# A change to a kernel

A Trainium2 kernel in Tile for eight cores. Each change is traced through the code before it is run; then its result is given, and at the end why.

## The inputs

From the reference program:

~~~python
kernel_name = 'mk_prb_d1_jaxref_r8_197b30'
_drawn_inputs = setup_float32
def setup_float32(seed: int=0):
    np.random.seed(seed)
    _w = jnp.asarray
    def _L0_attn_setup():
        import jax, jax.numpy as jnp
        import numpy as np
        import math
        HIDDEN = 128
        HEADS = 16
        HEAD_DIM = HIDDEN // HEADS
        key = jax.random.key(0)
        ks = jax.random.split(key, 7)
        B, S = (2, 256)
        scale = 1.0 / math.sqrt(HIDDEN)
        return {'x': jax.random.normal(ks[0], (B, S, HIDDEN), dtype=jnp.float32), 'Wq': jax.random.normal(ks[1], (HIDDEN, HIDDEN), dtype=jnp.float32) * scale, 'Wk': jax.random.normal(ks[2], (HIDDEN, HIDDEN), dtype=jnp.float32) * scale, 'Wv': jax.random.normal(ks[3], (HIDDEN, HIDDEN), dtype=jnp.float32) * scale, 'Wo': jax.random.normal(ks[4], (HIDDEN, HIDDEN), dtype=jnp.float32) * scale, 'quantum_phase': jax.random.normal(ks[5], (HEADS, HEAD_DIM), dtype=jnp.float32), 'quantum_amplitude': jnp.ones((HEADS, HEAD_DIM), dtype=jnp.float32)}
    _L0_attn_in = _L0_attn_setup()
    def _L0_ffn_setup():
        import jax, jax.numpy as jnp
        import numpy as np
        TOP_K = 2
        key = jax.random.key(0)
        k1, k2, k3, k4 = jax.random.split(key, 4)
        B, S, H, F, E = (2, 256, 128, 352, 8)
        hidden_states = jax.random.normal(k1, (B, S, H), dtype=jnp.float32)
        wqkv = jax.random.normal(k2, (3 * E, H), dtype=jnp.float32) * 0.02
        w1 = jax.random.normal(k3, (E, 2 * F, H), dtype=jnp.float32) * 0.02
        w2 = jax.random.normal(k4, (E, H, F), dtype=jnp.float32) * 0.02
        return {'hidden_states': hidden_states, 'wqkv': wqkv, 'w1': w1, 'w2': w2}
    _L0_ffn_in = _L0_ffn_setup()
    _d = {'L0_attn_x': _L0_attn_in['x'], 'L0_attn_Wq': _L0_attn_in['Wq'], 'L0_attn_Wk': _L0_attn_in['Wk'], 'L0_attn_Wv': _L0_attn_in['Wv'], 'L0_attn_Wo': _L0_attn_in['Wo'], 'L0_attn_quantum_phase': _L0_attn_in['quantum_phase'], 'L0_attn_quantum_amplitude': _L0_attn_in['quantum_amplitude'], 'L0_ffn_wqkv': _L0_ffn_in['wqkv'], 'L0_ffn_w1': _L0_ffn_in['w1'], 'L0_ffn_w2': _L0_ffn_in['w2']}
    _x0 = _d['L0_attn_x']
    _d['L0_attn_x'] = jax.random.normal(jax.random.fold_in(jax.random.key(0), 1), (1, 2048, 128), dtype=_x0.dtype)
    del _x0
    return _d
def setup_float32(seed=0):
    import zlib
    import numpy as np
    out = dict(_drawn_inputs(seed))
    spreads = {'L0_attn_quantum_amplitude': (1.0, 0.6)}
    factors = {'L0_attn_Wq': 3.564,
     'L0_attn_Wk': 3.18,
     'L0_attn_quantum_phase': 3.175,
     'L0_ffn_wqkv': 8.0,
     'L0_ffn_w1': 8.0,
     'L0_ffn_w2': 8.0}
    for name, (base, spread) in spreads.items():
        noise = np.random.default_rng([zlib.crc32(name.encode()), seed]).standard_normal(out[name].shape)
        drawn = base * np.exp(spread * noise) if base else spread * noise
        out[name] = jnp.asarray(drawn.astype(out[name].dtype))
    for name, factor in factors.items():
        out[name] = (out[name] * factor).astype(out[name].dtype)
    return out
def setup_inputs():
    return {k: jnp.asarray(v).astype(jnp.bfloat16) for k, v in setup_float32(0).items()}
~~~

## The kernel

This version passes the check below.

~~~python
import contextlib
import math
import numpy as np
import ml_dtypes
import concourse.bass as bass
import concourse.tile as tile
from concourse import mybir
F32 = mybir.dt.float32
F16 = mybir.dt.float16
BF = mybir.dt.bfloat16
I32 = mybir.dt.int32
OP = mybir.AluOpType
AF = mybir.ActivationFunctionType
AX = mybir.AxisListType
CORES = ("core_a", "core_b", "hbm")
ALL = [list(range(8))]
S = 2048
T = 16
OFF = 72.0
MS = 64.0
def input_shard_spec():
    return {
        "L0_attn_Wq": (None, CORES),
        "L0_attn_Wk": (None, CORES),
        "L0_attn_Wv": (None, CORES),
        "L0_attn_quantum_phase": (CORES, None),
        "L0_attn_quantum_amplitude": (CORES, None),
        "L0_ffn_w1": (CORES, None, None),
        "L0_ffn_w2": (CORES, None, None),
    }
NB, NP = 8, 8
def bc(ap, axis, n):
    a = ap.unsqueeze(axis)
    shape = list(a.shape)
    shape[axis] = n
    return a.to_broadcast(shape)
def kernel(tc: tile.TileContext, ins: dict, outs: list) -> None:
    nc = tc.nc
    x = ins["L0_attn_x"]
    out = outs[0]
    w1, w2, wqkv = ins["L0_ffn_w1"], ins["L0_ffn_w2"], ins["L0_ffn_wqkv"]
    Wo = ins["L0_attn_Wo"]
    tok = (np.arange(128)[:, None] * T + np.arange(T)[None, :]).astype(np.float64)
    ang = 2 * np.pi * tok / S
    sel_np = np.zeros((128, 36))
    for g in range(4):
        for d in range(9):
            sel_np[32 * g + d, 9 * (g % 2) + d] = 2.0 ** -14 if d < 8 else 1.0
            sel_np[32 * g + d, 18 + 9 * (g % 2) + d] = 1.0
    tri_np = np.broadcast_to(np.tril(np.ones((8, 8)), -1).reshape(1, 64), (128, 64))
    c32_np = np.concatenate([np.cos(ang), np.sin(ang), np.eye(128), tri_np], 1).astype(np.float32)
    sh = np.zeros((128, 128))
    sh[(np.arange(128) + 1) % 128, np.arange(128)] = 1.0
    c16_np = np.concatenate([
        np.eye(128).astype(ml_dtypes.bfloat16).view(np.uint16),
        (np.eye(128) - 1.0 / 128).astype(ml_dtypes.bfloat16).view(np.uint16),
        np.eye(128).astype(np.float16).view(np.uint16),
        sh.astype(np.float16).view(np.uint16),
        sel_np.astype(ml_dtypes.bfloat16).view(np.uint16)], 1).view(ml_dtypes.bfloat16)
    d32 = nc.inline_tensor(c32_np, name="c_f32")
    d16 = nc.inline_tensor(c16_np, name="c_b16")
    ET = mybir.EngineType
    with contextlib.ExitStack() as es:
        P = es.enter_context(tc.sbuf_pool(name="main", bufs=1))
        WK = es.enter_context(tc.sbuf_pool(name="work", bufs=2))
        PS = es.enter_context(tc.psum_pool(name="psS", bufs=2))
        PA = es.enter_context(tc.psum_pool(name="psA", bufs=1))
        PM = es.enter_context(tc.psum_pool(name="psM", bufs=1))
        PF = es.enter_context(tc.psum_pool(name="psF", bufs=2))
        es.enter_context(tc.manual_schedule(engines={ET.PE, ET.Activation, ET.DVE, ET.SP, ET.Pool}))
        def misc(shape, dt):
            return PM.tile(shape, dt, name="m", tag="m")
        def fbank(shape, dt):
            return PF.tile(shape, dt, name="f", tag="f")
        def warm(n, dst=None):
            if dst is None:
                dst = fbank([128, 512], F32)[:]
            while n > 0:
                w = min(n, 512)
                nc.tensor.matmul(dst[:, 0:w], lhsT=c16[:, 0:128], rhs=(xs[:, 0:4, :].rearrange("p t c -> p (t c)"))[:, 0:w], start=True, stop=True)
                n -= w
        acc = PA.tile([128, 2, 256], F32, name="acc")
        acc2 = acc[:].rearrange("p b c -> p (b c)")
        xs = P.tile([128, T, 128], BF, name="xs")
        xv = x.rearrange("o (p t) h -> (o p) t h", t=T)
        ph = P.tile([128, 16], BF, name="ph")
        am = P.tile([128, 16], BF, name="am")
        c16 = P.tile([128, 548], BF, name="c16")
        c32 = P.tile([128, 224], F32, name="c32")
        wn = P.tile([128, 3, 16], BF, name="wn")
        nc.scalar.dma_start(out=c16[:, 0:256], in_=d16[:, 0:256])
        nc.gpsimd.dma_start(out=ph[:], in_=ins["L0_attn_quantum_phase"].rearrange("h d -> (h d)").partition_broadcast(128))
        nc.scalar.dma_start(out=am[:], in_=ins["L0_attn_quantum_amplitude"].rearrange("h d -> (h d)").partition_broadcast(128))
        nc.scalar.preload_act_table(AF.Sin)
        for q in range(4):
            nc.sync.dma_start(out=xs[:, 4 * q:4 * q + 4, :], in_=xv[:, 4 * q:4 * q + 4, :])
        for i, n in enumerate(("q", "k", "v")):
            nc.gpsimd.dma_start(out=wn[:, i, :], in_=ins["L0_attn_W" + n][:, :])
        nc.sync.dma_start(out=c16[:, 256:548], in_=d16[:, 256:548])
        nc.sync.dma_start(out=c32[:], in_=d32[:])
        w1n = P.tile([88, 8, 128], BF, name="w1n")
        w2n = P.tile([128, 352], BF, name="w2n")
        nc.sync.dma_start(out=w1n[:], in_=w1[0, :, :].rearrange("(c p) h -> p c h", p=88))
        nc.sync.dma_start(out=w2n[:], in_=w2[0, :, :])
        wr = P.tile([24, 128], BF, name="wr")
        nc.sync.dma_start(out=wr[:], in_=wqkv[:, :])
        wo = P.tile([128, 128], BF, name="wo")
        nc.sync.dma_start(out=wo[:], in_=Wo[:, :])
        pid = nc.sync.partition_id()
        xo = P.tile([128, 2, 128], BF, name="xo")
        nc.sync.dma_start(out=xo[:], in_=xv[:, bass.ds(pid * 2, 2), :])
        idb, cmat, idh, shm = c16[:, 0:128], c16[:, 128:256], c16[:, 256:384].bitcast(F16), c16[:, 384:512].bitcast(F16)
        cs = c32[:, 0:32].rearrange("p (a t) -> p a t", a=2)
        sel, sel1 = c16[:, 512:530], c16[:, 530:548]
        idf, tri = c32[:, 32:160], c32[:, 160:224].rearrange("p (a b) -> p a b", a=8)
        KN = P.tile([128, T, 2, 32], F16, name="KN")
        QN = P.tile([128, T, 2, 2, 32], F16, name="QN")
        V = P.tile([128, T, 2, 32], F16, name="V")
        KS = P.tile([128, 2, 2, 32], F16, name="KS")
        WS = P.tile([128, 1088], BF, name="WS")
        U32 = mybir.dt.uint32
        flat = lambda t: t[:].rearrange("p t h d -> p (t h d)").bitcast(U32)
        nc.vector.memset(flat(KN), 0)
        nc.vector.memset(KN[:, :, :, 0:1], MS)
        nc.vector.memset(QN[:].rearrange("p t r h d -> p (t r h d)").bitcast(U32), 0)
        nc.vector.memset(KS[:].rearrange("p h g d -> p (h g d)").bitcast(U32), 0)
        avg = P.tile([128, 1], BF, name="avg")
        nc.gpsimd.memset(avg[:], 1.0 / 128)
        eps = P.tile([128, 1], F32, name="eps")
        nc.gpsimd.memset(eps[:], 1e-5)
        tix = P.tile([128, T, 2], I32, name="tix")
        nc.gpsimd.iota(tix[:], pattern=[[1, T], [0, 2]], base=0, channel_multiplier=0)
        nc.gpsimd.memset(flat(V), 0)
        nc.gpsimd.memset(V[:, :, :, 8:9], 2.0 ** -14)
        nc.gpsimd.memset(WS[96:128, 960:1088], 0.0)
        KB = P.tile([128, 2, T // 2, 128], F16, name="KB")
        nc.gpsimd.memset(KB[:].rearrange("p g j c -> p (g j c)").bitcast(U32), 0)
        KST = P.tile([128, 2, 128], F16, name="KST")
        nc.gpsimd.memset(KST[:].rearrange("p h c -> p (h c)").bitcast(U32), 0)
        mo = P.tile([128, 4, 16], F32, name="mo")
        RND = 1.5 * 2.0 ** 23
        nc.vector.tensor_scalar(mo[:, 0, :], ph[:], 1.0 / (2 * math.pi), 0.25, OP.mult, OP.add)
        nc.vector.tensor_scalar(mo[:, 1, :], mo[:, 0, :], RND, -RND, OP.add, OP.add)
        nc.vector.tensor_tensor(mo[:, 2, :], mo[:, 0, :], mo[:, 1, :], OP.subtract)
        nc.scalar.activation(mo[:, 3, :], mo[:, 2, :], AF.Sin, scale=6.283185)
        nc.scalar.preload_act_table(AF.Sqrt)
        xT = P.tile([128, T, 128], BF, name="xT")
        xc2 = P.tile([128, T, 128], BF, name="xc2")
        kz = KN[:].rearrange("p t h d -> p (t h d)")
        for _ in range(4):
            nc.tensor.matmul(acc2, lhsT=kz[:, 0:128], rhs=kz[:, 0:512], start=True, stop=True)
        def xq(q):
            pt = (misc if q == 2 else fbank)([128, 4, 128], BF)
            for t in range(4):
                nc.tensor.transpose(pt[:, t, :], xs[:, 4 * q + t, :], idb)
            nc.vector.tensor_copy(xT[:, 4 * q:4 * q + 4, :], pt[:])
        def center(q):
            c = acc2 if q == 2 else PS.tile([128, 512], F32, name="cq", tag="s")[:]
            nc.tensor.matmul(c, lhsT=cmat, rhs=xT[:, 4 * q:4 * q + 4, :].rearrange("p t c -> p (t c)"), start=True, stop=True)
            nc.scalar.activation(xc2[:, 4 * q:4 * q + 4, :].rearrange("p t c -> p (t c)"), c, AF.Square)
        mod2 = P.tile([128, 2, 16], F32, name="mod2")
        wc = P.tile([128, 48], F16, name="wc")
        pj = []
        def proj(u):
            pj.append(fbank([128, 8, 64], F32))
            for t in range(8):
                nc.tensor.matmul(pj[u][:, t, 0:48], lhsT=xT[:, 8 * u + t, :], rhs=wc[:], start=True, stop=True)
        xq(0)
        xq(1)
        xq(2)
        for i, c in enumerate((8.0 ** -0.25, 2.0 ** -0.5)):
            nc.vector.scalar_tensor_tensor(mod2[:, i, :], mo[:, 3, :], c, am[:], OP.mult, OP.mult)
        center(0)
        center(1)
        psw = misc([128, 3, 16], F32)
        nc.tensor.matmul(psw[:].rearrange("p a b -> p (a b)"), lhsT=cmat, rhs=wn[:].rearrange("p a b -> p (a b)"), start=True, stop=True)
        nc.vector.tensor_tensor(wc[:, 0:32].rearrange("p (a b) -> p a b", a=2), psw[:, 0:2, :], bc(mod2[:, 0, :], 1, 2), OP.mult)
        nc.vector.tensor_tensor(wc[:, 32:48], psw[:, 2, :], mod2[:, 1, :], OP.mult)
        xq(3)
        center(2)
        proj(0)
        center(3)
        proj(1)
        pvar = misc([128, T], F32)
        for t in range(T):
            nc.tensor.matmul(pvar[:, t:t + 1], lhsT=xc2[:, t, :], rhs=avg[:], start=True, stop=True)
        wt = PS.tile([128, 2, 1024], BF, name="wt", tag="s")
        for c in range(8):
            nc.tensor.transpose(wt[:, 0, 88 * c:88 * c + 88], w1n[:, c, :], idb[0:88, 0:88])
        for c in range(3):
            n = 96 if c == 2 else 128
            nc.tensor.transpose(wt[0:n, 1, 128 * c:128 * c + 128], w2n[:, 128 * c:128 * c + n], idb)
        warm(2560, acc2)
        n2 = P.tile([128, T, 2], F32, name="n2")
        nm = P.tile([128, 2], F32, name="nm")
        oh = P.tile([128, T, 2], F32, name="oh")
        sd = P.tile([128, T], F32, name="sd")
        rs = P.tile([128, T], F32, name="rs")
        ab = P.tile([128, 2, T], F32, name="ab")
        kv = P.tile([128, T, 32], F32, name="kv")
        ks = P.tile([128, T, 2, 8], F32, name="ks")
        kr = P.tile([128, 2, 8], F32, name="kr")
        oa = P.tile([128, 2, 2, T], F32, name="oa")
        ar = P.tile([128, 2, 2], F32, name="ar")
        for u in range(2):
            nc.vector.tensor_reduce(n2[:, 8 * u:8 * u + 8], pj[u][:, :, 16:32].rearrange("p t (h d) -> p t h d", h=2), AX.X, OP.max, apply_absolute_value=True)
        nc.vector.scalar_tensor_tensor(n2[:].bitcast(I32), n2[:].bitcast(I32), -16, tix[:], OP.bitwise_and, OP.bitwise_or)
        nc.vector.tensor_reduce(nm[:], n2[:].rearrange("p t h -> p h t"), AX.X, OP.max)
        for u in range(2):
            nc.scalar.copy(kv[:, 8 * u:8 * u + 8, :], pj[u][:, :, 16:48])
            if u == 0:
                nc.scalar.activation(sd[:], pvar[:], AF.Sqrt, bias=eps[:])
        nc.scalar.preload_act_table(AF.Exp)
        nc.vector.tensor_tensor(oh[:], n2[:], bc(nm[:], 1, T), OP.is_equal)
        nc.vector.reciprocal(rs[:], sd[:])
        for u in range(2):
            nc.vector.tensor_tensor(ks[:, 8 * u:8 * u + 8], pj[u][:, :, 16:32].rearrange("p t (h d) -> p t h d", h=2), bc(oh[:, 8 * u:8 * u + 8], 3, 8), OP.mult)
        nc.vector.tensor_tensor(ab[:], cs, bc(rs[:], 1, 2), OP.mult)
        def rot(dst, c0, t0, t1, cs=(0, 1)):
            for u in range(2):
                lo, hi = max(t0, 8 * u), min(t1, 8 * u + 8)
                for a in cs:
                    if lo < hi:
                        nc.vector.tensor_tensor(dst[:, lo:hi, :, 1 + 8 * a:9 + 8 * a],
                                                pj[u][:, lo - 8 * u:hi - 8 * u, c0:c0 + 16].rearrange("p t (h d) -> p t h d", h=2),
                                                bc(bc(ab[:, a, lo:hi], 2, 2), 3, 8), OP.mult)
        nc.vector.tensor_reduce(kr[:], ks[:].rearrange("p t h d -> p h d t"), AX.X, OP.add)
        nc.vector.tensor_tensor(oa[:], bc(ab[:], 1, 2), bc(oh[:].rearrange("p t h -> p h t"), 2, 2), OP.mult)
        rot(QN[:, :, 0], 0, 0, 4, (0,))
        nc.vector.tensor_reduce(ar[:], oa[:], AX.X, OP.add)
        rot(QN[:, :, 0], 0, 0, 4, (1,))
        KSd = KS[:].rearrange("p h g d -> p (h g d)")
        for h in range(2):
            nc.vector.tensor_tensor(KSd[:, 96 * h + 1:96 * h + 17].rearrange("p (a d) -> p a d", a=2), bc(kr[:, h], 1, 2), bc(ar[:, h], 2, 8), OP.mult)
        for a in range(2):
            nc.gpsimd.tensor_tensor(KN[:, :, :, 1 + 8 * a:9 + 8 * a], kv[:, :, 0:16].rearrange("p t (h d) -> p t h d", h=2), bc(bc(ab[:, a], 2, 2), 3, 8), OP.mult)
        vr = P.tile([128, T + 1, 16], F16, name="vr")
        nc.gpsimd.tensor_tensor(vr[:, 0:T, :], kv[:, :, 16:32], bc(rs[:], 2, 16), OP.mult)
        def qrep(t0, n):
            nc.vector.tensor_copy(QN[:, t0:t0 + n, 1], QN[:, t0:t0 + n, 0])
        def qxpose(dst, t0, n, eng):
            pt = misc([128, n, 128], F16)
            for t in range(n):
                src = QN[:, t0 + t] if isinstance(t0, int) else QN[:, bass.ds(t0 + t, 1)].rearrange("p o r h d -> p (o r) h d")
                nc.tensor.transpose(pt[:, t, :], src.rearrange("p r h d -> p (r h d)"), idh)
            eng(dst, pt[:])
        QT1, q2s = {}, {}
        def qt1(k):
            QT1[k] = WK.tile([128, 4, 128], F16, name="qt1", tag="qt1")
            qxpose(QT1[k][:], 4 * k, 4, nc.vector.tensor_copy)
        QT1[0] = WK.tile([128, 4, 128], F16, name="qt1", tag="qt1")
        qxpose(QT1[0][:, 0:2], 0, 2, nc.scalar.copy)
        WA = P.tile([128, 8, 1088], BF, name="WA")
        def share(dst, src, pat="R p f -> S p R f"):
            with tc.collective(replica_groups=ALL, shared_outs=[dst], sems=1) as cc:
                (recv,) = cc.sems
                inc = cc.remote_dma_broadcast_einops(dst, src, remote_sem=recv, repeat=pat)
                cc.wait_inc(recv, inc, acquire=[dst])
        kst = acc2[0:64, 0:128].bitcast(F16)
        for h in range(2):
            nc.tensor.transpose(kst[:, 128 * h:128 * h + 128], KS[:, h].rearrange("p g d -> p (g d)"), idh)
        nc.vector.tensor_copy(KST[0:64].rearrange("p h c -> p (h c)"), kst)
        qrep(0, 4)
        KT = P.tile([128, 8, 128], F16, name="KT")
        def ktmake():
            pt = PS.tile([128, 2, 8, 128], F16, name="ktp", tag="s")
            for j in range(8):
                nc.tensor.transpose(pt[:, j // 4, j % 4, :], KN[:, 2 * j:2 * j + 2, :, :].rearrange("p t h d -> p (t h d)"), idh)
            for j in range(2):
                nc.scalar.copy(KT[:, 4 * j:4 * j + 4, :], pt[:, j, 0:4, :])
        ktmake()
        def submax(b):
            ps = misc([128, 2, 2, 128], F32)
            for t in range(2):
                nc.tensor.matmul(ps[:, t].rearrange("p h c -> p (h c)"), lhsT=QT1[b // 2][:, 2 * (b % 2) + t, :], rhs=KST[:].rearrange("p h c -> p (h c)"), start=True, stop=True)
            sm = WK.tile([128, 2, 2], F32, name="sm", tag="sm")
            nc.vector.tensor_reduce(sm[:], ps[:], AX.X, OP.max)
            nc.vector.tensor_scalar(QN[:, 2 * b:2 * b + 2, :, :, 0], bc(sm[:], 2, 2), OFF, -1.0 / MS, OP.add, OP.mult)
        def q2make(b, n=2):
            q2 = WK.tile([128, 2 * n, 128], F16, name="qt2", tag=f"qt2{n}")
            qxpose(q2[:], 2 * b, 2 * n, nc.vector.tensor_copy)
            for j in range(n):
                q2s[b + j] = q2[:, 2 * j:2 * j + 2, :]
        nc.scalar.copy(WS[:, 0:704], wt[:, 0, 0:704])
        nc.scalar.copy(WS[:, 704:960], wt[:, 1, 0:256])
        nc.scalar.copy(WS[0:96, 960:1088], wt[0:96, 1, 256:384])
        submax(0)
        warm(2048, acc2)
        q2make(0, 1)
        warm(1024, acc2)
        psv = misc([128, 16], F32)
        nc.tensor.matmul(psv[:], lhsT=shm, rhs=vr[:, 0, :], start=True, stop=True)
        nc.vector.tensor_copy(vr[:, T, :], psv[:])
        for h in range(2):
            nc.gpsimd.tensor_tensor(V[:, :, h, 0:8], vr[:, 0:T, 8 * h:8 * h + 8], vr[:, 1:T + 1, 8 * h:8 * h + 8], OP.add)
        share(WA[:], WS[:])
        rot(QN[:, :, 0], 0, 4, 16)
        qrep(4, 12)
        for j, eng in ((4, nc.vector), (0, nc.gpsimd)):
            for g in range(2):
                eng.tensor_copy(KB[32 * g:32 * g + 32, g, j:j + 4, :], KT[32 * g:32 * g + 32, j:j + 4, :])
        wrT = P.tile([128, 24], F32, name="wrT")
        def wrmake():
            pt = misc([128, 24], BF)
            nc.tensor.transpose(pt[:], wr[:], idb[0:24, 0:24])
            nc.vector.tensor_copy(wrT[:], pt[:])
        xno = P.tile([128, 2, 128], F32, name="xno")
        xT32 = P.tile([128, 2, 128], F32, name="xT32")
        xTb = P.tile([128, 256], BF, name="xTb")
        mx = P.tile([128, 2, 24], F32, name="mx")
        pe = P.tile([128, 2, 8, 8], F32, name="pe")
        pm = P.tile([128, 2, 8], F32, name="pm")
        den = P.tile([128, 2, 8], F32, name="den")
        lg = P.tile([128, 2, 8], F32, name="lg")
        rk = P.tile([128, 2, 8, 8], F32, name="rk")
        rq = P.tile([128, 2, 8, 8], F32, name="rq")
        mk = P.tile([128, 2, 8], F32, name="mk")
        top = P.tile([128, 2], F32, name="top")
        cden = P.tile([128, 2], F32, name="cden")
        cw = P.tile([128, 2, 8], F32, name="cw")
        so = P.tile([128, 2, 6], F32, name="so")
        ma = P.tile([128, 2, 2], F32, name="ma")
        ro = P.tile([128, 2], F32, name="ro")
        mhalf = P.tile([128, 2], F32, name="mhalf")
        nc.gpsimd.memset(mhalf[:], -0.5)
        def own_st():
            for t in range(2):
                nc.vector.bn_stats(so[:, t, :], xo[:, t, :])
            for t in range(2):
                nc.vector.bn_aggr(ma[:, t, :], so[:, t, :])
            nc.gpsimd.tensor_scalar(ro[:], ma[:, :, 1], 1e-5, None, OP.add)
            nc.gpsimd.tensor_tensor(ro[:], ro[:], mhalf[:], OP.pow)
        def own_xn():
            for t in range(2):
                nc.vector.tensor_scalar(xno[:, t, :], xo[:, t, :], ma[:, t, 0:1], ro[:, t:t + 1], OP.subtract, OP.mult)
        def own_xT():
            pt = misc([128, 2, 128], F32)
            for t in range(2):
                nc.tensor.transpose(pt[:, t, :], xno[:, t, :], idf)
            nc.vector.tensor_copy(xT32[:], pt[:])
            nc.vector.tensor_copy(xTb[:], xT32[:].rearrange("p t c -> p (t c)"))
        def router1():
            pr = misc([128, 2, 24], F32)
            for t in range(2):
                nc.tensor.matmul(pr[:, t, :], lhsT=xT32[:, t, :], rhs=wrT[:], start=True, stop=True)
            nc.vector.tensor_copy(mx[:], pr[:])
            nc.gpsimd.tensor_tensor(pe[:], bc(mx[:, :, 0:8], 3, 8), bc(mx[:, :, 8:16], 2, 8), OP.mult)
        def router2():
            nc.vector.tensor_reduce(pm[:], pe[:], AX.X, OP.max)
            nc.gpsimd.tensor_tensor(pe[:], pe[:], bc(pm[:], 3, 8), OP.subtract)
        def router3():
            nc.scalar.activation(pe[:], pe[:], AF.Exp)
        def router4():
            nc.vector.tensor_reduce(den[:], pe[:], AX.X, OP.add)
            nc.vector.reciprocal(den[:], den[:])
            nc.gpsimd.tensor_tensor(pe[:], pe[:], bc(den[:], 3, 8), OP.mult)
            nc.gpsimd.tensor_tensor(pe[:], pe[:], bc(mx[:, :, 16:24], 2, 8), OP.mult)
        def router5():
            nc.vector.tensor_reduce(lg[:], pe[:], AX.X, OP.add)
            nc.vector.tensor_reduce(top[:], lg[:], AX.X, OP.max)
            nc.vector.tensor_tensor(rk[:], bc(lg[:], 2, 8), bc(lg[:], 3, 8), OP.is_equal)
            nc.gpsimd.tensor_tensor(rk[:], rk[:], bc(tri, 1, 2), OP.mult)
            nc.vector.tensor_tensor(rq[:], bc(lg[:], 2, 8), bc(lg[:], 3, 8), OP.is_gt)
            nc.gpsimd.tensor_tensor(rk[:], rk[:], rq[:], OP.add)
            nc.gpsimd.tensor_tensor(lg[:], lg[:], bc(top[:], 2, 8), OP.subtract)
        def router5b():
            nc.vector.tensor_reduce(mk[:], rk[:], AX.X, OP.add)
        def router6():
            nc.scalar.activation(lg[:], lg[:], AF.Exp)
        def router7():
            nc.vector.scalar_tensor_tensor(lg[:], mk[:], 2.0, lg[:], OP.is_lt, OP.mult)
            nc.vector.tensor_reduce(cden[:], lg[:], AX.X, OP.add)
            nc.vector.reciprocal(cden[:], cden[:])
            nc.vector.scalar_tensor_tensor(cw[:], lg[:], 0.5, bc(cden[:], 2, 8), OP.mult, OP.mult)
        evy = P.tile([128, 8, 2, 128], BF, name="evy")
        ysend = P.tile([128, 2, 128], BF, name="ysend")
        yacc = P.tile([128, 2, 128], F32, name="yacc")
        F = {}
        def h1(dst, e, off, n):
            nc.tensor.matmul(dst, lhsT=WA[:, e, off:off + n], rhs=xTb[:], start=True, stop=True)
        def f_pe1a(e):
            pa = fbank([128, 2, 256], F32)
            for c in range(2):
                h1(pa[:, c, :], e, 128 * c, 128)
            F[e] = dict(pa=pa)
        def f_pe1b(e):
            p2 = fbank([128, 2, 256], F32)
            h1(p2[0:96, 0, :], e, 256, 96)
            h1(p2[0:96, 1, :], e, 608, 96)
            F[e]["p2"] = p2
        def f_act1(e):
            f = F[e]
            f["th"] = WK.tile([128, 3, 256], F32, name="th", tag="th")
            nc.scalar.activation(f["th"][:, 0:2, :], f["pa"][:], AF.Tanh, scale=0.5)
        def f_act2(e):
            f = F[e]
            nc.scalar.activation(f["th"][0:96, 2, :], f["p2"][0:96, 0, :], AF.Tanh, scale=0.5)
        def f_dve1a(e):
            f = F[e]
            f["u"] = WK.tile([128, 3, 256], F32, name="u", tag="u")
            f["he"] = WK.tile([128, 3, 256], BF, name="he", tag="he")
            nc.vector.scalar_tensor_tensor(f["u"][:, 0:2, :], f["th"][:, 0:2, :], 1.0, f["pa"][:], OP.add, OP.mult)
        def f_dve1b(e):
            f = F[e]
            u, th, p2 = f["u"], f["th"], f["p2"]
            nc.vector.scalar_tensor_tensor(u[0:96, 2, :], th[0:96, 2, :], 1.0, p2[0:96, 0, :], OP.add, OP.mult)
            nc.vector.tensor_tensor(f["he"][0:96, 2, :], u[0:96, 2, :], p2[0:96, 1, :], OP.mult)
        def f_pe2(e):
            pg = fbank([128, 2, 256], F32)
            for c in range(2):
                h1(pg[:, c, :], e, 352 + 128 * c, 128)
            F[e]["pg"] = pg
        def f_dve2(e):
            f = F[e]
            nc.vector.tensor_tensor(f["he"][:, 0:2, :], f["u"][:, 0:2, :], f["pg"][:], OP.mult)
        def f_pe3(e):
            he = F[e]["he"]
            py = misc([128, 2, 128], F32)
            for t in range(2):
                for c in range(3):
                    n = 96 if c == 2 else 128
                    nc.tensor.matmul(py[:, t, :], lhsT=he[0:n, c, 128 * t:128 * t + 128], rhs=WA[0:n, e, 704 + 128 * c:832 + 128 * c], start=(c == 0), stop=(c == 2))
            F[e]["py"] = py
        def f_dve3(e):
            py = F[e]["py"]
            for t in range(2):
                dst = ysend if e == 7 else yacc
                src = xo if e == 0 else yacc
                nc.vector.scalar_tensor_tensor(dst[:, t, :], py[:, t, :], cw[:, t, e:e + 1], src[:, t, :], OP.mult, OP.add)
        def ffn_share():
            share(evy[:].rearrange("p r t c -> p r (t c)"), ysend[:].rearrange("p t c -> p (t c)"))
        NS = NB * NP
        P0 = 3
        pts, o = {}, {}
        fc = P.tile([128, T], BF, name="fc")
        ones = P.tile([128, 1], BF, name="ones")
        nc.gpsimd.memset(ones[:], 1.0)
        evs = [P.tile([128, 512], F16, name=f"ev{k}") for k in range(4)]
        def scores(i):
            b, k, par = i // NP, i % NP // 2, i % 2
            sc = PS.tile([128, 2, 2, 256], F32, name="sc", tag="s")
            for jj in range(2):
                for h in range(2):
                    g = 2 * par + h
                    a, r = (KT[32 * g:32 * g + 32], q2s[b][32 * g:32 * g + 32]) if par or i < 4 else (KB[:, g], q2s[b])
                    nc.tensor.matmul(sc[:, h, jj, :], lhsT=a[:, 2 * k + jj, :], rhs=r.rearrange("p t c -> p (t c)"), start=True, stop=True)
            return sc
        def expo(i, sc):
            pt = WK.tile([128, 2, 2, 256], BF, name="pt", tag="pt", bufs=6)
            nc.scalar.activation(pt[:], sc[:], AF.Exp)
            pts[i] = pt
        def pv2(i, last=NP // 2 - 1):
            b, k = i // NP, i % NP // 2
            for jj in range(2):
                for par in range(2):
                    for h in range(2):
                        g = 2 * par + h
                        nc.tensor.matmul(acc[32 * g:32 * g + 32, b % 2, :], lhsT=V[:, 2 * (2 * k + jj) + par, h, :], rhs=pts[i + par][:, h, jj, :], start=(k + jj == 0), stop=(k == last and jj == 1))
        def nat7():
            nat = misc([128, 2, 2, 9], F32)
            for t in range(2):
                nc.tensor.matmul(nat[:, t].rearrange("p h d -> p (h d)"), lhsT=o[7][0][:, 128 * t:128 * t + 128], rhs=sel1, start=(t == 0), stop=False)
            o[7].append(nat)
        def pvn(i):
            nat = o[7][1]
            k, par = i % NP // 2, i % 2
            for jj in range(2):
                for h in range(2):
                    for t in range(2):
                        nc.tensor.matmul(nat[:, t, h, :], lhsT=pts[i][:, h, jj, 128 * t:128 * t + 128], rhs=V[:, 2 * (2 * k + jj) + par, h, 0:9],
                                         start=False, stop=(jj + par + h + t == 4))
        def fin7():
            nat = o[7].pop()
            rl = P.tile([128, 2, 2], F32, name="rl7")
            on = P.tile([128, 2, 2, 8], F16, name="on7")
            nc.vector.reciprocal(rl[:], nat[:, :, :, 8])
            nc.vector.scalar_tensor_tensor(on[:], nat[:, :, :, 0:8], 2.0 ** -14, bc(rl[:], 3, 8), OP.mult, OP.mult)
            o[7].append(on)
        def fin1(b, n):
            oT = WK.tile([128, 256 * n], BF, name="oT", tag=f"oT{n}")
            nc.vector.tensor_copy(oT[:], acc[:, b % 2:b % 2 + n, :].rearrange("p b c -> p (b c)"))
            o[b] = [oT]
        def fin2(b, n):
            oT = o[b][0]
            nat = misc([128, 2 * n, 2, 9], F32)
            for t in range(2 * n):
                nc.tensor.matmul(nat[:, t].rearrange("p h d -> p (h d)"), lhsT=oT[:, 128 * t:128 * t + 128], rhs=sel, start=True, stop=True)
            rl = WK.tile([128, 2 * n, 2], F32, name="rl", tag=f"rl{n}")
            on = WK.tile([128, 2 * n, 2, 8], F16, name="on", tag=f"on{n}")
            nc.vector.reciprocal(rl[:], nat[:, :, :, 8])
            nc.vector.tensor_tensor(on[:], nat[:, :, :, 0:8], bc(rl[:], 3, 8), OP.mult)
            o[b].append(on)
        def fin3(b, n, dst=None):
            on = o[b][1]
            po = misc([16, 2 * n, 128], F16)
            for t in range(2 * n):
                nc.tensor.transpose(po[:, t, :], on[:, t].rearrange("p h d -> p (h d)"), idh)
            if dst is not None:
                nc.vector.tensor_copy(dst, po[:].rearrange("p t c -> p (t c)"))
                return
            osend = WK.tile([16, 256 * n], F16, name="osend", tag=f"osend{n}")
            nc.vector.tensor_copy(osend[:], po[:].rearrange("p t c -> p (t c)"))
            share(evs[b // 2][:, 256 * (b % 2):256 * (b % 2 + n)], osend[:], "R p f -> S (R p) f")
        def fin4(b, n, check=True):
            ev = evs[b // 2][:, 256 * (b % 2):256 * (b % 2 + n)]
            pf = fbank([128, 2 * n, 128], F32)
            for t in range(2 * n):
                nc.tensor.matmul(pf[:, t, :], lhsT=ev[:, 128 * t:128 * t + 128], rhs=wo[:], start=True, stop=True)
            ot = WK.tile([128, 2 * n, 128], BF, name="ot", tag=f"ot{n}", bufs=4 if n == 2 else 2)
            nc.vector.tensor_tensor(ot[:], pf[:], evy[:, b:b + n].rearrange("p r t c -> p (r t) c"), OP.add)
            if check:
                nc.vector.tensor_scalar(fc[:, 2 * b:2 * b + 2 * n], pf[:, :, 0], 0.0, 0.0, OP.mult, OP.is_equal)
            nc.sync.dma_start(out=out.rearrange("o (p t) h -> (o p) t h", t=T)[:, 2 * b:2 * b + 2 * n, :], in_=ot[:])
        def exact():
            nc.vector.memset(QN[:, :, :, :, 0:1], 0.0)
            mp = P.tile([128, 2, 2, 2], F32, name="mp")
            oall = P.tile([16, S], F16, name="oall")
            with tc.For_i(0, NB, 1) as b:
                qe = WK.tile([128, 2, 128], F16, name="qe", tag="qe")
                qxpose(qe[:], 2 * b, 2, nc.vector.tensor_copy)
                for t in range(2):
                    for g in range(4):
                        se = PS.tile([128, 2, 512], F32, name="se", tag="s")
                        for c in range(2):
                            nc.tensor.matmul(se[:, c, :], lhsT=qe[32 * g:32 * g + 32, t, :], rhs=KT[32 * g:32 * g + 32, 4 * c:4 * c + 4, :].rearrange("p j c -> p (j c)"), start=True, stop=True)
                        nc.vector.tensor_reduce(mp[:, t, g % 2, g // 2:g // 2 + 1], se[:].rearrange("p a c -> p (a c)"), AX.X, OP.max)
                sm = WK.tile([128, 2, 2], F32, name="sm", tag="sm")
                nc.vector.tensor_reduce(sm[:], mp[:], AX.X, OP.max)
                nc.vector.tensor_scalar(QN[:, bass.ds(2 * b, 2), :, :, 0], bc(sm[:], 2, 2), -1.0 / MS, None, OP.mult)
                q2 = WK.tile([128, 2, 128], F16, name="qx", tag="qx")
                qxpose(q2[:], 2 * b, 2, nc.vector.tensor_copy)
                q2s[0] = q2[:]
                for i in range(NP):
                    expo(i, scores(i))
                    if i % 2:
                        pv2(i - 1)
                fin1(0, 1)
                fin2(0, 1)
                fin3(0, 1, oall[:, bass.ds(256 * b, 256)])
            for k in range(4):
                share(evs[k][:], oall[:, 512 * k:512 * k + 512], "R p f -> S (R p) f")
            for k in range(4):
                fin4(2 * k, 2, False)
        A = {i: [] for i in range(NS)}
        M = {p: [] for p in range(NS // 2)}
        D = {p: [] for p in range(NS // 2)}
        E = {p: [] for p in range(NS // 2)}
        def at(d, i, f, *a):
            d[i].append((f, a))
        FIN = [(0, 2), (2, 2), (4, 2), (6, 1), (7, 1)]
        for b, n in FIN[:4]:
            at(M, 4 * (b + n), fin1, b, n)
        at(M, 0, qxpose, QT1[0][:, 2:4], 2, 2, nc.vector.tensor_copy)
        at(M, 0, submax, 1)
        at(D, 0, own_st)
        at(E, 0, wrmake)
        at(D, 1, own_xn)
        at(M, 2, q2make, 1, 1)
        at(E, 2, own_xT)
        at(M, 3, router1)
        at(D, 3, router2)
        at(A, 8, router3)
        at(D, 4, router4)
        at(D, 5, router5)
        at(D, 6, router5b)
        at(A, 14, router6)
        at(D, 7, router7)
        at(M, 4, qt1, 1)
        at(M, 5, submax, 2)
        at(E, 5, submax, 3)
        at(E, 6, q2make, 2)
        for k in range(2, 4):
            at(M, 8 * k - (7 if k == 2 else 8), qt1, k)
            at(M, 8 * k - 4, submax, 2 * k)
            at(M, 8 * k - 3, submax, 2 * k + 1)
            at(M, 8 * k - 2, q2make, 2 * k)
        for b, n in FIN[:3]:
            at(M, 4 * (b + n) + (2 if b == 0 else 1), fin2, b, n)
            at(M, 4 * (b + n) + (3 if b == 0 else 2), fin3, b, n)
        for e in range(8):
            p = P0 + 3 * e
            at(E, p, f_pe1a, e)
            at(A, 2 * p + 2, f_act1, e)
            at(D, p + 1, f_dve1a, e)
            at(E, p + 1, f_pe1b, e)
            at(A, 2 * p + 4, f_act2, e)
            at(D, p + 2, f_dve1b, e)
            at(E, p + 2, f_pe2, e)
            at(D, p + 3, f_dve2, e)
        for e in range(8):
            p = P0 + 3 * e + (5 if e == 0 else 4 if e < 7 else 3)
            at(E, p, f_pe3, e)
            at(E, p, f_dve3, e)
        at(D, P0 + 25, ffn_share)
        at(E, 28, fin2, 6, 1)
        at(E, 29, fin4, 0, 2)
        at(E, 29, fin3, 6, 1)
        at(E, 30, fin4, 2, 2)
        def run(d, i):
            for f, a in d[i]:
                f(*a)
        for i in range(NS):
            sc = scores(i)
            if i % 2 == 0 and i:
                p = i // 2 - 1
                if p < 2 or p >= P0 + 24:
                    warm(768 if p < 2 else 256)
                run(E, p)
            expo(i, sc)
            run(A, i)
            if i % 2:
                p = i // 2
                if i >= 3:
                    pv2(i - 3, NP // 2 - (2 if i == NS - 1 else 1))
                if i == NS - 1:
                    fin1(7, 1)
                    nat7()
                    pvn(i - 1)
                elif p < 2:
                    warm(768)
                run(M, p)
                run(D, p)
        pvn(NS - 1)
        fin7()
        fin3(7, 1)
        for b, n in FIN[2:]:
            fin4(b, n)
        fi = P.tile([1, 1], I32, name="fi")
        pc = misc([1, T], F32)
        nc.tensor.matmul(pc[:], lhsT=ones[:], rhs=fc[:], start=True, stop=True)
        with nc.allow_low_precision("a count"):
            nc.vector.tensor_reduce(fi[:], pc[:], AX.X, OP.add)
        good = nc.values_load(fi[0:1, 0:1], min_val=0, max_val=S)
        with tc.If(good < S, preferred_fallthrough_block=False):
            exact()
~~~

## The check

Each version is built for the chip and then run in the instruction-level simulator with its race detector on. The run must end, and the outputs must be finite and agree with the reference within bounds. A version can fail by a data race, a semaphore race, a deadlock, NaN or inf, wrong values, a read of memory that it has not written, or a refusal by the build. The simulator fills memory that was never written with NaN and refuses most reads of bytes that still belong to an earlier tile. Tile gives a tile its slot at its first write; tiles of one tag take their slots in the order in which the code first writes them, while other ready work may be reordered; a deadlock over slots is found when the kernel is built. The race detector takes semaphore waits and drains, with what follows from them, as order. Queue order serves between TensorE's matmuls and transposes, except in the row-tile case below; on another engine it does not order a compute instruction's write after an earlier compute instruction's read, whatever the distance. It also counts as data races, when nothing orders them, two engines on one PSUM bank and 32-partition quadrant, reads included; two matmuls from different row tiles of one tiling mode into one bank and quadrant; and two Pool instructions in which different Q7 cores both read or both write the same 16 partitions, the cores being counted from each operand's start partition. A wait on an engine's compute instruction covers its earlier compute instructions. Most reads of SBUF or PSUM bytes last written under another tensor's name are refused, padding included.

## Change 1, to the kernel above

~~~diff
--- before.py
+++ after.py
@@ -294,11 +294,10 @@
         for h in range(2):
             nc.gpsimd.tensor_tensor(V[:, :, h, 0:8], vr[:, 0:T, 8 * h:8 * h + 8], vr[:, 1:T + 1, 8 * h:8 * h + 8], OP.add)
         share(WA[:], WS[:])
-        rot(QN[:, :, 0], 0, 4, 16)
-        qrep(4, 12)
-        for j, eng in ((4, nc.vector), (0, nc.gpsimd)):
+        def kbmake(eng, j):
             for g in range(2):
                 eng.tensor_copy(KB[32 * g:32 * g + 32, g, j:j + 4, :], KT[32 * g:32 * g + 32, j:j + 4, :])
+        kbmake(nc.gpsimd, 0)
         wrT = P.tile([128, 24], F32, name="wrT")
         def wrmake():
             pt = misc([128, 24], BF)
@@ -551,22 +550,25 @@
         for b, n in FIN[:4]:
             at(M, 4 * (b + n), fin1, b, n)
         at(M, 0, qxpose, QT1[0][:, 2:4], 2, 2, nc.vector.tensor_copy)
-        at(M, 0, submax, 1)
+        at(M, 0, kbmake, nc.vector, 4)
+        at(M, 0, rot, QN[:, :, 0], 0, 4, 16)
+        at(M, 0, qrep, 4, 12)
+        at(E, 0, submax, 1)
         at(D, 0, own_st)
-        at(E, 0, wrmake)
+        at(E, 1, wrmake)
         at(D, 1, own_xn)
         at(M, 2, q2make, 1, 1)
         at(E, 2, own_xT)
-        at(M, 3, router1)
-        at(D, 3, router2)
-        at(A, 8, router3)
-        at(D, 4, router4)
-        at(D, 5, router5)
-        at(D, 6, router5b)
-        at(A, 14, router6)
-        at(D, 7, router7)
+        at(E, 3, router1)
+        at(D, 4, router2)
+        at(A, 10, router3)
+        at(D, 5, router4)
+        at(D, 6, router5)
+        at(D, 7, router5b)
+        at(A, 16, router6)
+        at(D, 8, router7)
         at(M, 4, qt1, 1)
-        at(M, 5, submax, 2)
+        at(E, 4, submax, 2)
         at(E, 5, submax, 3)
         at(E, 6, q2make, 2)
         for k in range(2, 4):
~~~

### Trace

1. The hunks in order.
   - Hunk 1 removes `rot(QN[:, :, 0], 0, 4, 16)` and `qrep(4, 12)` from the stretch before the loop. It wraps the KB copies in `kbmake` and issues only the Pool half (`kbmake(nc.gpsimd, 0)`) there. It touches QN tokens 4 to 15, PSUM tiles `pj[0]`, `pj[1]` (tag "f", two slots), KB and KT.
   - Hunk 2 puts `kbmake(nc.vector, 4)`, `rot` and `qrep` into M[0], behind the QT1[0] `qxpose`. It moves `submax(1)` to E[0], `wrmake` to E[1], `router1` to E[3], the other router steps one pair later, and `submax(2)` to E[4]. It touches tag "m" (one slot), QN, wrT, mx, pe, lg and cw.

2. Run order. At odd i=2p+1 the loop issues scores, expo, A[i], the matmuls of `pv2` if i>=3, then `warm(768)` if p<2, then M[p], D[p]. At even i=2p+2 it issues scores, possibly `warm`, E[p], expo, A. So E[p] comes after M[p] and D[p], and before M[p+1].
   `tc.manual_schedule(engines={ET.PE, ET.Activation, ET.DVE, ET.SP, ET.Pool})` names all five engines, which reads as keeping each engine in code order.

3. Is KB complete before its reads? `scores` uses KB only when par is 0 and i>=4. Trip i=4 has k=2 and reads j=4,5; i=6 reads j=6,7; i=8 (b=1, k=0) reads j=0,1.
   The vector half j=4..7 is issued at i=1. The Pool half j=0..3 is issued before the loop, after the `nc.gpsimd.memset(KB...)` on the same queue, and each core keeps its own start partitions 0 and 32 for source and destination. Tile orders the reads behind both writes. This closes.

4. Is QN 4..15 written before use? `qt1(1)` in M[4] (i=9) is the first reader of tokens 4..7, and `rot` and `qrep` in M[0] (i=1) precede it. `submax(2)` in E[4] (i=10) needs QT1[1], made at i=9, and writes column 0 of tokens 4,5. `submax(3)` follows at i=12 and `q2make(2)` at i=14, before scores(16). `qrep` copies column 0 as the memset zero, ahead of every submax that writes those tokens. This closes.

5. `submax(1)` in E[0] runs at i=2, after `QT1[0][:, 2:4]` is filled at i=1. `q2make(1, 1)` in M[2] runs at i=5, and its result is first read at i=8. The order holds.

6. The router chain, in trips:
   - wrmake i=4, own_xT i=6, router1 i=8
   - router2 i=9, router3 i=10, router4 i=11
   - router5 i=13, router5b i=15, router6 i=16
   - router7 i=17

   The first reader of cw is `f_dve3(0)` in E[8], at i=18. One trip is left, and each value is written earlier in code. `f_pe1a(0)` in E[3] needs xTb from E[2], which also holds.

7. Tag "m", one slot. The moved users `submax`, `wrmake` and `router1` each write and finish reading their tile inside one call. At i=8, `router1` ends before any other misc tile; E[4] holds only `submax(2)` on misc, while `f_pe1b(0)` uses tag "f". No misc tile stays open across another one's first write.

8. Tag "f", two slots. The holders before the loop are `pj.append(fbank([128, 8, 64], F32))`, twice. After xq(0), xq(1) and xq(3) have been read, `pj[0]` and `pj[1]` occupy both slots. A slot is freed after the last reader of its tile.
   In the passing version the last reader is `rot(..., 4, 16)` before the loop. Now it is `rot` in M[0]: for u=0 it reads tokens 4..8 of `pj[0]`, and for u=1 tokens 8..16 of `pj[1]`. So both slots stay held until i=1, M[0].

9. Does anything ask for tag "f" between `proj(1)` and that `rot`? The calls before the loop are `warm(2560, acc2)`, `warm(2048, acc2)` and `warm(1024, acc2)`; these pass a destination and take no slot. The transposes there use misc or PS.
   In the loop, trip i=0 has p undefined and calls no warm. Trip i=1 has p=0; the test `i >= 3` fails, `i == NS - 1` fails, and `elif p < 2: warm(768)` runs with `dst=None`. Then `dst = fbank([128, 512], F32)[:]` takes a third tile of tag "f", and its first matmul is issued just before `run(M, p)`.

10. Follow the wait. The warm matmul on TensorE needs the slot of `pj[0]`, so it needs the `rot` multiplies of M[0] on VectorE. VectorE's order in M[0] is the `qxpose` copy into `QT1[0][:, 2:4]`, the two `kbmake` copies, `rot`, then `qrep`.
    The `qxpose` copy reads a misc PSUM tile filled by two `nc.tensor.transpose` instructions, which stand after the warm matmuls on TensorE. TensorE waits at warm for `rot`; VectorE waits at the copy for the transposes; the transposes stand behind warm. That is a closed cycle.

11. Could the cycle open? A slot may not be given while `pj` has an outstanding reader. The second slot is no way out, since `pj[1]` is read by the same `rot`, after the same copy.
    Only moving the transposes ahead of warm on TensorE, or `rot` ahead of the copy on VectorE, would break it. The context names both engines as manually scheduled, so code order stands. The Trainium skill's TensorE page describes only weight loads being pulled ahead, with matmuls staying in program order, so the hardware opens nothing either.

12. Remaining places. The warm at i=2 and i=4 would take tag "f" slots after `rot`, which is harmless. QT1 rotation: QT1[2] at M[9] takes QT1[0]'s slot, last read at i=2. WK tag "sm" is read at once. The moved operands keep their engine and memory: VectorE reads `pj` in PSUM as one tensor, with ab in SBUF. No new operand is illegal.

13. Weighing. Data order, router timing and misc slots all hold. The one fault is the tag "f" cycle at trip i=1. It lies on every schedule that keeps code order and would be met when slots are assigned, before any simulation. Forecast: a deadlock over slots found by the build, the remaining doubt being whether the scheduler may reorder ready work despite the manual schedule.

Verdict before the run: it deadlocks (chance of passing: 8 in 100).

### Result

The version deadlocked.

~~~text
concourse.bass_interp.DeadlockException: Deadlock detected!
Tile f_408 (needed by I-409, InstMatmult from kernel.py::80) is waiting for a slot of tag 'f' (without tag= or offset=, a tile's tag is its name) of pool 'psF' (bufs=2); all of that tag's slots are held by f_220, f_232.
If the tiles on a line above must be live at the same time, raise bufs= for their tag or give some of them another tag.
Core 0, ins I-410, InstMatmult from kernel.py::80 deadlocked waiting for instruction I-409, InstMatmult from kernel.py::80 to start in instruction I-410
Core 0, ins I-412, InstMatmult from kernel.py::245 deadlocked waiting for instruction I-410, InstMatmult from kernel.py::80 to start in instruction I-412
Core 0, ins I-413, InstMatmult from kernel.py::245 deadlocked waiting for instruction I-412, InstMatmult from kernel.py::245 to start in instruction I-413
Core 0, ins I-414, InstTensorCopy from kernel.py::246 deadlocked waiting for instruction I-413, InstMatmult from kernel.py::245 to complete in instruction I-414
Core 0, ins I-414, InstTensorCopy from kernel.py::246 deadlocked waiting for instruction I-412, InstMatmult from kernel.py::245 to complete in instruction I-414
Core 0, ins I-415, InstTensorCopy from kernel.py::299 deadlocked waiting for instruction I-414, InstTensorCopy from kernel.py::246 to start in instruction I-415
Core 0, ins I-416, InstTensorCopy from kernel.py::299 deadlocked waiting for instruction I-415, InstTensorCopy from kernel.py::299 to start in instruction I-416
Core 0, ins I-417, InstTensorTensor from kernel.py::224 deadlocked waiting for instruction I-416, InstTensorCopy from kernel.py::299 to start in instruction I-417
Core 0, ins I-418, InstTensorTensor from kernel.py::224 deadlocked waiting for instruction I-417, InstTensorTensor from kernel.py::224 to start in instruction I-418
Core 0, ins I-419, InstTensorTensor from kernel.py::224 deadlocked waiting for instruction I-418, InstTensorTensor f
~~~

## Trying a fix

Steps 9 and 10 found it: `f_408` is the third "f" tile, `f_220` and `f_232` are `pj`. I-409 and I-410 (warm) hold back transposes I-412 and I-413, copy I-414 and `rot` from I-417. This warm needs a free bank: `acc2` is idle until `pv2(0)`.

~~~diff
--- before.py
+++ after.py
@@ -620,5 +620,5 @@
                     pvn(i - 1)
                 elif p < 2:
-                    warm(768)
+                    warm(768, None if p else acc2)
                 run(M, p)
                 run(D, p)
~~~

At i=1 warm takes no slot, so the transposes, the copy and `rot` can proceed; the warms at i=2 and i=3 ask for tag "f" behind `rot`. `acc2` was last read by the KST copy, and `pv2(0)` at i=3 starts its groups afresh after the warm writes, in queue order across all 128 rows. No space is added. The moved router and `submax` calls were never simulated, which leaves a small risk of a hidden second fault. Chance of passing: 90 in 100.

The patched version passed the check.

The run confirms that the build and the simulator accept the patched version; it was not run on a chip. `f_408` is the third "f" tile only in that two are still held; in code order it is the sixth, after those of `xq(0)`, `xq(1)`, `xq(3)` and the two `proj` calls. The patch cures the fault: the warm at i=1 asks for no "f" slot, and every moved call stays where the change put it. It gives up nothing of the change. `run(M, p)` ahead of `warm(768)` would also open the cycle, but hold that warm until `rot`'s reads of `pj[0]` are done; no run tested this.

## Why change 1 failed

The deciding rule, from the message and the code: a slot stays taken until the last access to its tile, write or read, is done, and under a `manual_schedule` that lists its engine a first write that finds all of its tag's slots held holds all that follows on that engine in the region. If, for every slot of the tag, that last reader depends on anything held there, no slot ever comes free. Before the change `rot(QN[:, :, 0], 0, 4, 16)` stood before the loop, ahead of any `warm(768)`, so both `pj` tiles had had their last read in code order.

On a chip. The build stops while the instructions are being ordered, so no program exists and nothing reaches a chip.

The trace in hindsight. The forecast was right, by the real cause. Steps 8 to 10 decided it.

Step 11 is false in "Only moving the transposes ahead of warm on TensorE, or `rot` ahead of the copy on VectorE, would break it": the patched version moves neither and gives `warm` the bank `acc2` at p=0.

Five smaller slips do not touch the verdict. Step 3's "each core keeps its own start partitions 0 and 32" fails by the check's count: in the KB memset, which starts at partition 0, Q7 core 2 writes partitions 32 to 47, and in the copy that starts at 32 core 0 writes them, so the order rests on Tile's tracking of the overlapping write, not on the shared queue. Step 4 calls `qt1(1)` the first reader of tokens 4..7, but `qrep` in M[0] already reads them. Step 9's "The transposes there use misc or PS" leaves out the two `kst` transposes, which write `acc2`; they take no "f" slot either. Step 9 also calls `p` undefined at i=0, but the loops that fill the schedule left it at 27; trip i=0 just does not use it. Step 12 leaves out the `warm(768)` at i=3, which also comes after `rot`.

The result settles the doubt in step 13, whether the scheduler reorders despite the manual schedule: it did not. The closures of steps 3 to 7 are supported by the pass of the patched version, in the simulator.

To carry over. When a tile's last reader is moved later under a manual schedule, list every first write of that tag now ahead of it, helpers with a default destination included, and check whether the reader waits on anything queued behind that write.
